# A change to a kernel

A Trainium2 kernel in raw Bass. Each change is traced through the code before it is run; then its result is given, and at the end why.

## The inputs

From the reference program:

~~~python
kernel_name = 'mk_gnn_resnorm_d2_gnn_r32_7e04f8'
~~~

The reference program's inputs, by name, type and shape:

~~~text
x: float32 [3125, 128]
src: int32 [53125]
dst: int32 [53125]
edge_attr_64: float32 [53125, 64]
L0_gnn_Wq: float32 [128, 128]
L0_gnn_bq: float32 [128]
L0_gnn_Wk: float32 [128, 128]
L0_gnn_bk: float32 [128]
L0_gnn_Wv: float32 [128, 128]
L0_gnn_bv: float32 [128]
L0_gnn_Wo: float32 [128, 128]
L0_gnn_bo: float32 [128]
L0_gnn_g1: float32 [128]
L0_gnn_b1: float32 [128]
L0_gnn_g2: float32 [128]
L0_gnn_b2: float32 [128]
L0_gnn_W1: float32 [128, 512]
L0_gnn_bf1: float32 [512]
L0_gnn_W2: float32 [512, 128]
L0_gnn_bf2: float32 [128]
L1_gnn_Wq: float32 [128, 128]
L1_gnn_bq: float32 [128]
L1_gnn_Wk: float32 [128, 128]
L1_gnn_bk: float32 [128]
L1_gnn_Wv: float32 [128, 128]
L1_gnn_bv: float32 [128]
L1_gnn_We: float32 [64, 128]
L1_gnn_Wskip: float32 [128, 128]
L1_gnn_bskip: float32 [128]
L1_gnn_g1: float32 [128]
L1_gnn_b1: float32 [128]
L1_gnn_g2: float32 [128]
L1_gnn_b2: float32 [128]
L1_gnn_Wf1: float32 [128, 512]
L1_gnn_bf1: float32 [512]
L1_gnn_Wf2: float32 [512, 128]
L1_gnn_bf2: float32 [128]
~~~

## The kernel

This version passes the check below. Parts that the changes do not touch are left out, as marked.

~~~python
from contextlib import ExitStack
import concourse.bass as bass
from concourse import mybir
F32 = mybir.dt.float32
BF16 = mybir.dt.bfloat16
I32 = mybir.dt.int32
U32 = mybir.dt.uint32
U8 = mybir.dt.uint8
ACT = mybir.ActivationFunctionType
ALU = mybir.AluOpType
AX = mybir.AxisListType
ds = bass.ds
# ... lines 13 to 15 left out
D = 128
H = 8
C = D // H
FF = 512
ED = 64
NB = 26
NP = NB * P
PAIRS = NB // 2
J = 16
G = 26
T = J * G
EP = T * P
CH = G * P
HALF = G // 2
UNIT = HALF * P
BIG = 3e38
EPS = 1e-5
def build(nc, a, out):
    kv_table = nc.dram_tensor("kv_table", (NP, 2 * D), F32, kind="Internal").ap()
    v_edges = nc.dram_tensor("v_edges", (P, T * D), F32, kind="Internal").ap()
    rel_dram = nc.dram_tensor("rel_dram", (G, J * P), BF16, kind="Internal").ap()
    block_dram = nc.dram_tensor("block_dram", (G, J), I32, kind="Internal").ap()
    with ExitStack() as ctx:
        def sb(name, shape, dt=F32):
            return ctx.enter_context(nc.sbuf_tensor(name, shape, dt))
        def sem(name):
            return ctx.enter_context(nc.semaphore(name))
# ... lines 43 to 47 left out
        KV = sb("KV", [P, 2, J, 2 * D])
# ... lines 49 to 86 left out
        PS = [ctx.enter_context(nc.psum_tensor(f"PS{b}", [P, 512], F32)) for b in range(8)]
# ... lines 88 to 90 left out
        kv_out = [KV[:, 0, k, :] for k in range(2)]
# ... lines 92 to 95 left out
        ea = [AG1[0:ED, hh * 8 * P:(hh + 1) * 8 * P] for hh in range(2)]
# ... lines 97 to 101 left out
        dstG = OHT[0:G, 0, :, :].rearrange("p a n -> p (a n)").bitcast(I32)
# ... lines 103 to 121 stand in the diff
        gathered = [sem(f"gathered{s}") for s in range(2)]
# ... lines 123 to 129 stand in the diff
                self.i, self.per = 0, 0
            def loop(self, i, per):
                self.base, self.n, self.i, self.per = self.base + self.n, 0, i, per
            def end(self, trips):
                assert self.n == self.per, (self.n, self.per)
                self.base, self.n, self.i, self.per = self.base + trips * self.per, 0, 0, 0
# ... lines 136 to 142 stand in the diff
            sp.dma_start(X[:, :].rearrange("p (b d) -> p b d", b=NB), a["x"].rearrange("(b p) d -> p b d", p=P)).then_inc(S["x_loaded"], 16)
            sp.dma_start(dstG.rearrange("g (j e) -> g j e", j=J),
                         a["dst"][1:EP + 1].rearrange("(j g e) -> g j e", j=J, g=G)).then_inc(S["dstg_loaded"], 16)
            sp.dma_start(dst_edge, a["dst_edge"]).then_inc(S["dste_loaded"], 16)
            sp.dma_start(dst_first[:, :], a["dst_first"].rearrange("(a t) -> a t", a=1).broadcast_to([P, T])).then_inc(S["dste_loaded"], 16)
            for h in range(H):
                sp.dma_start(dstB[h * J:(h + 1) * J, :],
                             bass.AP(a["dst"].tensor, 0, [[CH, J], [1, CH + 2]])).then_inc(S["chunks_loaded"], 16)
                sp.dma_start(srcB[h * J:(h + 1) * J, :],
                             a["src"].rearrange("(j n) -> j n", j=J)).then_inc(S["chunks_loaded"], 16)
            def w(dst, src):
                sp.dma_start(dst, src).then_inc(S["weights_loaded"], 16)
            row = lambda v: v.rearrange("(a n) -> a n", a=1)
            col = lambda v: v.rearrange("(n a) -> n a", a=1)
            for n, q in enumerate(("q", "k", "v")):
                for l in range(2):
                    w(Wp[l][:, n * D:(n + 1) * D], a[f"L{l}_gnn_W{q}"])
                    w(Bp[l][:, n * D:(n + 1) * D], row(a[f"L{l}_gnn_b{q}"]))
            w(Wp[1][:, 3 * D:4 * D], a["L1_gnn_Wskip"])
            w(Bp[1][:, 3 * D:4 * D], row(a["L1_gnn_bskip"]))
# ... lines 163 to 170 left out
                    w(bf1[l][:, c:c + 1], col(a[f"L{l}_gnn_bf1"][c * P:(c + 1) * P]))
# ... lines 172 to 178 stand in the diff
            sp.dma_start(block_row[:, :], block_dram.rearrange("g j -> (g j)").rearrange("(a n) -> a n", a=1)).then_inc(S["block_loaded"], 16)
# ... lines 180 to 209 stand in the diff
            sp.dma_start(out[full * P:N, :], Y[0:N - full * P, full * P:(full + 1) * P]).then_inc(S["out_stored"], 16)
            sp.wait_ge(S["out_stored"], 32)
        @block.gpsimd
        def _(pool):
            g = nc.gpsimd
            g.memset(ones[:, :], 1.0).then_inc(S["consts_made"], 1)
            g.memset(ident[:, :], 0.0).then_inc(S["consts_made"], 1)
# ... lines 217 to 223 stand in the diff
                   allow_small_or_imprecise_dtypes=True).then_inc(S["consts_made"], 1)
            g.iota(iota_part[:, :], pattern=[[P, 2]], base=0, channel_multiplier=1,
                   allow_small_or_imprecise_dtypes=True).then_inc(S["consts_made"], 1)
            pool.wait_ge(S["weights_loaded"], 16 * WEIGHTS)
            for l in range(2):
# ... lines 229 to 270 stand in the diff
            for l in range(2):
# ... lines 272 to 329 stand in the diff
            roots(6)
# ... lines 331 to 346 stand in the diff
            pe.wait_ge(S["weights_loaded"], 16 * WEIGHTS)
            def turn(src, base):
# ... lines 349 to 357 stand in the diff
            for l in range(2):
                Wd = (3 + l) * D
# ... lines 360 to 383 stand in the diff
                                o = PS[q4][:, jj * P:(jj + 1) * P]
                                e0 = (j % 8) * P
                                te.matmul(o, OHT[:, hh, 0, e0:e0 + P], QT[:, ds(blk, P)], start=True, stop=False)
                                last = te.matmul(o, OHT[:, hh, 1, e0:e0 + P], QT[:, ds(blk + P, P)], start=False, stop=True)
# ... lines 388 to 415 stand in the diff
                            pe.wait_ge(pv_ready[2 * st + q], i * 2 + (l * J + 2))
# ... lines 417 to 435 stand in the diff
                        if l == 0:
                            te.matmul(o, ones[:, :], bo[:, :], start=True, stop=False)
                            last = te.matmul(o, lhs, Wo[:, :], start=False, stop=True)
# ... lines 439 to 463 stand in the diff
            prep = Steps(dve, "prep_step")
            stat = Steps(dve, "stat_step")
            xc = [0]
            def scan(o, gate, data, init, op0, op1):
# ... lines 468 to 501 stand in the diff
            dve.sem_inc(S["sum1_free"], 4)
# ... lines 503 to 509 stand in the diff
            prep.run(v.tensor_tensor(rel_edge[:, :], dst_edge, dst_first[:, :], ALU.subtract))
            dve.wait_ge(S["chunks_loaded"], 16 * 2 * H)
# ... lines 512 to 515 left out
            prep.run(v.tensor_reduce(cols[:, 1:2], SAME_N[:, :], AX.X, ALU.min))
# ... lines 517 to 526 stand in the diff
            prep.run(v.scalar_tensor_tensor(LOOP1[:, :], FB[:, 1:CH + 1], 1.0, LB[:, :], ALU.is_equal, ALU.mult))
            dve.wait_ge(S["x_loaded"], 16)
            with dve.Fori(0, PAIRS) as i:
                stat.loop(i, 2)
                for k in range(2):
                    block_stats(X[:, ds(i * 256 + k * P, P)], k, i)
            stat.end(PAIRS)
            inv_std(1)
            dve.wait_ge(S["weights_loaded"], 16 * WEIGHTS)
            for l in range(2):
                soft = Steps(dve, "soft_step")
                soft.base = SOFT * l
# ... lines 539 to 563 stand in the diff
                        dve.wait_ge(gathered[s], i * 256 + 256 * (PAIRS * l + 1))
# ... lines 565 to 589 stand in the diff
                soft.run(exchange(True, 2, ALU.add, ALU.max))
                soft.run(scan(F1, ADD_P[:, :], LB[:, :], cols[:, 2:3], ALU.add, ALU.max))
                scan(rev(MB[:, :]), rev(ADD_N[:, :]), rev(F1), -BIG, ALU.add, ALU.max).then_inc(S["xc_col"], 1)
# ... lines 593 to 599 stand in the diff
                    dve.sem_inc(S["soft_step"], 1)
                    soft.n += 1
                scan(F1, SAME_P[:, :], LB[:, :], 0.0, ALU.mult, ALU.add).then_inc(S["xc_col"], 1)
                soft.run(exchange(True, 0, ALU.mult, ALU.add))
                soft.run(scan(F1, SAME_P[:, :], LB[:, :], cols[:, 2:3], ALU.mult, ALU.add))
                scan(rev(MB[:, :]), rev(SAME_N[:, :]), rev(F1), 0.0, ALU.mult, ALU.max).then_inc(S["xc_col"], 1)
                soft.run(exchange(False, 1, ALU.mult, ALU.max))
                soft.run(scan(rev(MB[:, :]), rev(SAME_N[:, :]), rev(F1), cols[:, 2:3], ALU.mult, ALU.max))
# ... lines 608 to 621 stand in the diff
                                            ALU.is_equal).then_inc(pv_ready[u], 1)
                            dve.wait_ge(v_loaded[u], i * 16 + 16 * (l * 8 + 1))
                            v4 = V4[u].rearrange("p (m h c) -> p m h c", m=HALF, h=H)
                            at = ae4[:, q * HALF:(q + 1) * HALF, :, ds(i + 8 * st, 1)].broadcast_to([P, HALF, H, C])
                            v.tensor_tensor(v4, v4, at, ALU.mult).then_inc(pv_ready[u], 1)
                        for m in range(HALF):
# ... lines 628 to 649 stand in the diff
                    stat.end(PAIRS)
                inv_std(2 if l == 0 else 4)
                with dve.Fori(0, PAIRS) as i:
# ... lines 653 to 667 stand in the diff
                    stat.end(PAIRS)
                inv_std(3 if l == 0 else 5)
            with dve.Fori(0, PAIRS) as i:
# ... lines 671 to 679 stand in the diff
                stat.end(PAIRS)
            inv_std(6)
            with dve.Fori(0, PAIRS) as i:
                for k in range(2):
                    normalise(Y[:, ds(i * 256 + k * P, P)], X, i, k).then_inc(S["out_made"], 1)
SOFT = 11
# ... lines 686 to 725 left out
~~~

## The check

Each version is built for the chip and then run in the instruction-level simulator with its race detector on. The run must end, and the outputs must be finite and agree with the reference within bounds. A version can fail by a data race, a semaphore race, a deadlock, NaN or inf, wrong values, a read of memory that it has not written, or a refusal by the build. The simulator fills memory that was never written with NaN and refuses most reads of bytes that still belong to an earlier tile. The race detector takes semaphore waits and drains, with what follows from them, as order. Queue order serves between TensorE's matmuls and transposes, except in the row-tile case below; on another engine it does not order a compute instruction's write after an earlier compute instruction's read, whatever the distance. It also counts as data races, when nothing orders them, two engines on one PSUM bank and 32-partition quadrant, reads included; two matmuls from different row tiles of one tiling mode into one bank and quadrant; and two Pool instructions in which different Q7 cores both read or both write the same 16 partitions, the cores being counted from each operand's start partition. A wait on an engine's compute instruction covers its earlier compute instructions. Most reads of SBUF or PSUM bytes last written under another tensor's name are refused, padding included.

## Change 1, to the kernel above

~~~diff
--- before.py
+++ after.py
@@ -103,19 +103,22 @@
         relG = REL[0:G, 0, :]
         blkG = OHT[0:G, 1, 0, 0:J].bitcast(I32)
         dst_edge = OHT[:, 1, 1, 0:T].bitcast(I32)
-        names = """x_loaded dstg_loaded dste_loaded chunks_loaded weights_loaded consts_made
-            rel_made rel_stored block_loaded prep_step
+        S = {n: sem(n) for n in """x_loaded dstg_loaded dste_loaded chunks_loaded weights_loaded
+            rel_stored block_loaded out_stored""".split()}
+        counts = """consts_made rel_made prep_step kv_copied kv_free v_free
+            unit_summed0 unit_summed1 unit_summed2 unit_summed3
             gather_begun rel_begun stat_step moment_step var_ready sd_ready rs_ready
             xn_ready tp_ready ht_ready proj_ready q_made x_kept
             ln_affine sum_ready att_ready res_ready hidden_ready gelu_ready ffn_ready ffn_added
-            out_made out_stored
+            out_made
             oht_ready qe_ready prod_done e_ready e_used l_ready lt_ready lb_ready f_done batch_step
             xc_col xc_row xc_scanned xc_back soft_step shifted exp_ready aet_ready aet_used
             agg_zeroed unit_step sum0_ready sum0_free sum1_ready sum1_free sum1_added act_col
             """.split()
-        S = {n: sem(n) for n in names}
+        S.update((n, sem(n)) for n in counts)
+        def done(name, n):
+            return S[name], n + 1
         kv_stored = [sem(f"kv_stored{k}") for k in range(2)]
-        kv_copied = sem("kv_copied")
         idx_loaded = [sem(f"idx_loaded{s}") for s in range(2)]
         rel_loaded = [sem(f"rel_loaded{s}") for s in range(2)]
         ea_loaded = [sem(f"ea_loaded{s}") for s in range(2)]
@@ -123,7 +126,6 @@
         v_stored = [sem(f"v_stored{s}") for s in range(2)]
         v_loaded = [sem(f"v_loaded{u}") for u in range(4)]
         pv_ready = [sem(f"pv_ready{u}") for u in range(4)]
-        unit_summed = [sem(f"unit_summed{u}") for u in range(4)]
         class Steps:
             def __init__(self, eng, name):
                 self.eng, self.s, self.base, self.n = eng, S[name], 0, 0
@@ -136,7 +138,7 @@
             def run(self, ins):
                 ins.then_inc(self.s, 1)
                 self.n += 1
-                self.eng.wait_ge(self.s, self.i * self.per + (self.base + self.n))
+                self.eng.wait_ge(self.s, self.i * self.per + (self.base + self.n + 1))
         block = ctx.enter_context(nc.Block())
         @block.sync
         def _(sp):
@@ -172,7 +174,7 @@
             for n, v in enumerate(("g1", "b1", "g2", "b2")):
                 w(gb[:, n:n + 1], col(a[f"L0_gnn_{v}"]))
                 w(GB[:, n, :], row(a[f"L1_gnn_{v}"]).broadcast_to([P, D]))
-            sp.wait_ge(S["rel_made"], 2)
+            sp.wait_ge(*done("rel_made", 2))
             sp.dma_start(rel_dram, relG).then_inc(S["rel_stored"], 16)
             sp.dma_start(block_dram, blkG).then_inc(S["rel_stored"], 16)
             sp.wait_ge(S["rel_stored"], 32)
@@ -180,30 +182,33 @@
             for l in range(2):
                 with sp.Fori(0, PAIRS) as i:
                     for k in range(2):
-                        sp.wait_ge(kv_copied, i * 2 + (l * NB + k + 1))
+                        sp.wait_ge(*done("kv_copied", i * 2 + (l * NB + k + 1)))
                         sp.dma_start(kv_table[ds(i * 256 + k * P, P), :], kv_out[k]).then_inc(kv_stored[k], 16)
+                    for k in range(2):
+                        sp.wait_ge(kv_stored[k], i * 16 + 16 * (PAIRS * l + 1))
+                        sp.sem_inc(S["kv_free"], 1)
                 with sp.Fori(0, PAIRS) as i:
                     for s in range(2):
-                        sp.wait_ge(gathered[s], i * 256 + l * 256 * PAIRS)
+                        sp.wait_ge(*done("l_ready", i * 8 + (8 * PAIRS * l + 4 * s)))
                         sp.dma_start(idx[:, s, :], a["src_batch"][ds(i * 2 + s, 1), :, :].rearrange("a p j -> (a p) j")).then_inc(idx_loaded[s], 16)
-                        sp.wait_ge(S["oht_ready"], i * 8 + 8 * PAIRS * l + (4 * s if s else 0))
+                        sp.wait_ge(*done("oht_ready", i * 8 + 8 * PAIRS * l + (4 * s if s else 0)))
                         sp.sem_inc(S["rel_begun"], 1)
                         sp.dma_start(REL[:, s, :], rel_dram[ds(i * 2 + s, 1), :].broadcast_to([P, J * P])).then_inc(rel_loaded[s], 16)
                         if l:
                             for hh in range(2):
-                                sp.wait_ge(S["e_ready"], i * 8 + 4 * s)
+                                sp.wait_ge(*done("e_ready", i * 8 + 4 * s))
                                 sp.dma_start(ea[hh], a["edge_batch"][ds(i * 2 + s, 1), :, hh * 8 * P:(hh + 1) * 8 * P]
                                              .rearrange("a p j -> (a p) j")).then_inc(ea_loaded[hh], 16)
                 for s in range(2):
                     sp.wait_ge(v_stored[s], 16 * PAIRS * (l + 1))
-                    sp.wait_ge(S["f_done"], NB * (l + 1))
+                    sp.wait_ge(*done("f_done", NB * (l + 1)))
                 with sp.Fori(0, J // 2) as i:
                     for q in range(2):
                         for st in range(2):
                             u = 2 * st + q
-                            sp.wait_ge(unit_summed[u], i + l * (J // 2))
+                            sp.wait_ge(*done(f"unit_summed{u}", i + l * (J // 2)))
                             sp.dma_start(V4[u], v_edges[:, ds(i * (G * P) + (st * (J // 2) * G + q * HALF) * P, UNIT)]).then_inc(v_loaded[u], 16)
-            sp.wait_ge(S["out_made"], NB)
+            sp.wait_ge(*done("out_made", NB))
             full = N // P
             sp.dma_start(out[0:full * P, :].rearrange("(b p) d -> p b d", p=P),
                          Y[:, 0:full * P].rearrange("p (b d) -> p b d", b=full)).then_inc(S["out_stored"], 16)
@@ -217,7 +222,7 @@
             g.memset(srow[:, :, :], 0.0).then_inc(S["consts_made"], 1)
             g.memset(FB[:, 0:1], -BIG).then_inc(S["consts_made"], 1)
             g.memset(QT[:, NP:NP + P], 0.0).then_inc(S["consts_made"], 1)
-            pool.wait_ge(S["consts_made"], 5)
+            pool.wait_ge(*done("consts_made", 5))
             g.affine_select(out=ident[:, :], in_=ident[:, :], compare_op=ALU.not_equal, fill=1.0,
                             base=0, pattern=[[-1, P]], channel_multiplier=1).then_inc(S["consts_made"], 1)
             g.iota(iota_row[:, :], pattern=[[1, P]], base=0, channel_multiplier=0,
@@ -229,42 +234,42 @@
                 if l:
                     with pool.Fori(0, PAIRS) as i:
                         for k in range(2):
-                            pool.wait_ge(S["xn_ready"], i * 2 + (2 * NB + k + 1))
+                            pool.wait_ge(*done("xn_ready", i * 2 + (2 * NB + k + 1)))
                             g.tensor_copy(X[:, ds(i * 256 + k * P, P)], xn[k]).then_inc(S["x_kept"], 1)
                 for k in range(2):
                     pool.wait_ge(kv_stored[k], 16 * PAIRS * (l + 1))
-                pool.wait_ge(S["prep_step"], 8)
+                pool.wait_ge(*done("prep_step", 8))
                 with pool.Fori(0, PAIRS) as i:
                     for s in range(2):
                         pool.wait_ge(idx_loaded[s], i * 16 + 16 * (PAIRS * l + 1))
-                        pool.wait_ge(S["l_ready"], i * 8 + 8 * PAIRS * l + (4 if s else 0))
-                        pool.wait_ge(v_stored[s], i * 16 + 16 * PAIRS * l)
+                        pool.wait_ge(*done("l_ready", i * 8 + 8 * PAIRS * l + (4 if s else 0)))
+                        pool.wait_ge(*done("v_free", i * 2 + (NB * l + s)))
                         pool.sem_inc(S["gather_begun"], 1)
                         for j in range(J):
                             g.indirect_dma_start(KV[:, s, j, :], None, kv_table,
                                                  bass.IndirectOffsetOnAxis(ap=idx[:, s, j:j + 1], axis=0)).then_inc(gathered[s], 16)
-                pool.wait_ge(S["f_done"], NB * (l + 1))
+                pool.wait_ge(*done("f_done", NB * (l + 1)))
                 for st in range(2):
                     g.memset(AGG[st][:, :], 0.0).then_inc(S["agg_zeroed"], 1)
                 if l:
                     with pool.Fori(0, PAIRS) as i:
                         for k in range(2):
-                            pool.wait_ge(S["xn_ready"], i * 2 + (3 * NB + k + 1))
-                            pool.wait_ge(S["ffn_added"], i * 2 + 2 * PAIRS)
+                            pool.wait_ge(*done("xn_ready", i * 2 + (3 * NB + k + 1)))
+                            pool.wait_ge(*done("ffn_added", i * 2 + 2 * PAIRS))
                             g.tensor_tensor(hN[k], xn[k], GB[:, 0, :], ALU.mult).then_inc(S["ln_affine"], 1)
-                            pool.wait_ge(S["ln_affine"], i * 4 + (2 * k + 1))
+                            pool.wait_ge(*done("ln_affine", i * 4 + (2 * k + 1)))
                             g.tensor_tensor(hN[k], hN[k], GB[:, 1, :], ALU.add).then_inc(S["ln_affine"], 1)
                     with pool.Fori(0, PAIRS) as i:
                         for k in range(2):
-                            pool.wait_ge(S["xn_ready"], i * 2 + (4 * NB + k + 1))
+                            pool.wait_ge(*done("xn_ready", i * 2 + (4 * NB + k + 1)))
                             g.tensor_tensor(hN[k], xn[k], GB[:, 2, :], ALU.mult).then_inc(S["ln_affine"], 1)
-                            pool.wait_ge(S["ln_affine"], i * 4 + (4 * PAIRS + 2 * k + 1))
+                            pool.wait_ge(*done("ln_affine", i * 4 + (4 * PAIRS + 2 * k + 1)))
                             g.tensor_tensor(hN[k], hN[k], GB[:, 3, :], ALU.add).then_inc(S["ln_affine"], 1)
         @block.scalar
         def _(act):
             sc = nc.scalar
             def roots(n):
-                act.wait_ge(S["var_ready"], n)
+                act.wait_ge(*done("var_ready", n))
                 sc.activation(SD[:, :], RS[:, :], ACT.Sqrt).then_inc(S["sd_ready"], 1)
             act.sem_inc(S["sum0_free"], 4)
             act.wait_ge(S["weights_loaded"], 16 * WEIGHTS)
@@ -272,58 +277,60 @@
                 if l == 0:
                     roots(1)
                 if l == 0:
-                    act.wait_ge(S["prep_step"], 8)
+                    act.wait_ge(*done("prep_step", 8))
                 with act.Fori(0, PAIRS) as i:
-                    act.wait_ge(S["tp_ready"], i + (2 * PAIRS * l + 1))
+                    act.wait_ge(*done("tp_ready", i + (2 * PAIRS * l + 1)))
                     if l == 0:
                         sc.activation(hT, PS[0][:, 0:256], ACT.Identity, bias=gb[:, 1:2], scale=gb[:, 0:1]).then_inc(S["ht_ready"], 1)
                     else:
                         sc.activation(hT, PS[0][:, 0:256], ACT.Copy).then_inc(S["ht_ready"], 1)
                     for k in range(2):
-                        act.wait_ge(S["q_made"], i * 2 + (NB * l + k + 1))
-                        act.wait_ge(kv_stored[k], i * 16 + 16 * PAIRS * l)
-                        sc.activation(kv_out[k], PS[1 + k][:, D:3 * D], ACT.Copy).then_inc(kv_copied, 1)
+                        act.wait_ge(*done("q_made", i * 2 + (NB * l + k + 1)))
+                        act.wait_ge(*done("kv_free", i * 2 + (NB * l + k)))
+                        sc.activation(kv_out[k], PS[1 + k][:, D:3 * D], ACT.Copy).then_inc(S["kv_copied"], 1)
                 with act.Fori(0, PAIRS) as i:
                     for s in range(2):
                         if l == 0:
                             act.wait_ge(gathered[s], i * 256 + 256)
                         else:
-                            act.wait_ge(S["e_used"], i * 8 + 4 * s + 4)
+                            act.wait_ge(*done("e_used", i * 8 + 4 * s + 4))
                         act.dma_start(v_edges.rearrange("p (j n) -> p j n", j=J)[:, :, ds(i * 256 + s * P, P)],
                                       KV[:, s, :, D:2 * D]).then_inc(v_stored[s], 16)
-                        act.wait_ge(S["lt_ready"], i * 2 + (NB * l + s + 1))
+                        act.wait_ge(*done("lt_ready", i * 2 + (NB * l + s + 1)))
                         sc.activation(LB[:, ds(i * 256 + s * P, P)], PS[6][:, s * P:(s + 1) * P], ACT.Copy).then_inc(S["lb_ready"], 1)
-                act.wait_ge(S["shifted"], l + 1)
+                        act.wait_ge(v_stored[s], i * 16 + 16 * (PAIRS * l + 1))
+                        act.sem_inc(S["v_free"], 1)
+                act.wait_ge(*done("shifted", l + 1))
                 sc.activation(LB[:, :], LB[:, :], ACT.Exp).then_inc(S["exp_ready"], 1)
                 for b in range(0, G, 4):
-                    act.wait_ge(S["aet_ready"], 7 * l + b // 4 + 1)
+                    act.wait_ge(*done("aet_ready", 7 * l + b // 4 + 1))
                     w_ = min(4, G - b) * P
                     sc.activation(AE[:, b * P:b * P + w_], PS[b // 4 % 4][:, 0:w_], ACT.Copy).then_inc(S["aet_used"], 1)
-                act.wait_ge(S["agg_zeroed"], 2 * (l + 1))
+                act.wait_ge(*done("agg_zeroed", 2 * (l + 1)))
                 with act.Fori(0, J // 2) as i:
                     for q in range(2):
                         for m in range(HALF):
                             n = q * HALF + m
                             if m % 4 == 0:
-                                act.wait_ge(S["sum0_ready"], i * 8 + (l * 64 + q * 4 + m // 4 + 1))
+                                act.wait_ge(*done("sum0_ready", i * 8 + (l * 64 + q * 4 + m // 4 + 1)))
                             first = act.value_load(dst_first[0:1, ds(i * G + n, 1)], min_val=0, max_val=N)
                             p = PS[m // 4][:, m % 4 * P:(m % 4 + 1) * P]
-                            act.wait_ge(S["act_col"], i * (2 * G) + (l * 16 * G + 2 * n))
+                            act.wait_ge(*done("act_col", i * (2 * G) + (l * 16 * G + 2 * n)))
                             sc.activation(QT[:, ds(first, 1)], p[:, 0:1], ACT.Identity, bias=QT[:, ds(first, 1)]).then_inc(S["act_col"], 1)
                             sc.activation(QT[:, ds(first + 1, P - 1)], p[:, 1:P], ACT.Copy).then_inc(S["act_col"], 1)
                             if m % 4 == 3 or m == HALF - 1:
-                                act.wait_ge(S["act_col"], i * (2 * G) + (l * 16 * G + 2 * n + 2))
+                                act.wait_ge(*done("act_col", i * (2 * G) + (l * 16 * G + 2 * n + 2)))
                                 act.sem_inc(S["sum0_free"], 1)
                 roots(2 if l == 0 else 4)
                 with act.Fori(0, PAIRS) as i:
-                    act.wait_ge(S["tp_ready"], i + (PAIRS * (2 * l + 1) + 1))
+                    act.wait_ge(*done("tp_ready", i + (PAIRS * (2 * l + 1) + 1)))
                     if l == 0:
                         sc.activation(hT, PS[0][:, 0:256], ACT.Identity, bias=gb[:, 3:4], scale=gb[:, 2:3]).then_inc(S["ht_ready"], 1)
                     else:
                         sc.activation(hT, PS[0][:, 0:256], ACT.Copy).then_inc(S["ht_ready"], 1)
                     for c in range(4):
                         if c % 2 == 0:
-                            act.wait_ge(S["hidden_ready"], i * 2 + (2 * PAIRS * l + c // 2 + 1))
+                            act.wait_ge(*done("hidden_ready", i * 2 + (2 * PAIRS * l + c // 2 + 1)))
                         sc.activation(gT[:, c, :], PS[1 + c // 2][:, c % 2 * 256:(c % 2 + 1) * 256], ACT.Gelu,
                                       bias=bf1[l][:, c:c + 1]).then_inc(S["gelu_ready"], 1)
                 roots(3 if l == 0 else 5)
@@ -331,16 +338,18 @@
         @block.tensor
         def _(pe):
             te = nc.tensor
+            for n in counts:
+                pe.sem_inc(S[n], 1)
             xc = [0]
             def exchange(col, part):
                 xc[0] += 1
-                pe.wait_ge(S["xc_col"], xc[0])
+                pe.wait_ge(*done("xc_col", xc[0]))
                 te.matmul(PS[7][0:1, 0:P], col, ident[:, :], start=True, stop=True).then_inc(S["xc_row"], 1)
-                pe.wait_ge(S["xc_scanned"], xc[0])
+                pe.wait_ge(*done("xc_scanned", xc[0]))
                 te.matmul(PS[7][:, P:P + 1], part, ones[0:1, 0:1], start=True, stop=True).then_inc(S["xc_back"], 1)
             fwd, bwd = srow[0:1, 0, 0:P], srow[0:1, 1, 1:P + 1]
-            pe.wait_ge(S["consts_made"], 8)
-            pe.wait_ge(S["prep_step"], 6)
+            pe.wait_ge(*done("consts_made", 8))
+            pe.wait_ge(*done("prep_step", 6))
             te.matmul(PS[7][0:1, 0:P], cols[:, 0:1], ident[:, :], start=True, stop=True)
             te.matmul(PS[7][0:1, P:2 * P], cols[:, 1:2], ident[:, :], start=True, stop=True).then_inc(S["xc_row"], 1)
             exchange(FB[:, CH:CH + 1], fwd)
@@ -349,9 +358,9 @@
                 def body(i):
                     for k in range(2):
                         if src is xn:
-                            pe.wait_ge(S["xn_ready"], i * 2 + (base[0] + k + 1))
+                            pe.wait_ge(*done("xn_ready", i * 2 + (base[0] + k + 1)))
                         else:
-                            pe.wait_ge(S["ln_affine"], i * 4 + (2 * k + 2))
+                            pe.wait_ge(*done("ln_affine", i * 4 + (2 * k + 2)))
                         last = te.transpose(PS[0][:, k * P:(k + 1) * P], src[k], ident[:, :])
                     last.then_inc(S["tp_ready"], 1)
                 return body
@@ -360,24 +369,24 @@
                 t = turn(xn, [2 * NB * l])
                 with pe.Fori(0, PAIRS) as i:
                     t(i)
-                    pe.wait_ge(S["ht_ready"], i + (2 * PAIRS * l + 1))
-                    pe.wait_ge(S["q_made"], i * 2 + NB * l)
-                    pe.wait_ge(kv_copied, i * 2 + NB * l)
+                    pe.wait_ge(*done("ht_ready", i + (2 * PAIRS * l + 1)))
+                    pe.wait_ge(*done("q_made", i * 2 + NB * l))
+                    pe.wait_ge(*done("kv_copied", i * 2 + NB * l))
                     for k in range(2):
                         te.matmul(PS[1 + k][:, 0:Wd], ones[:, :], Bp[l][:, :], start=True, stop=False)
                         te.matmul(PS[1 + k][:, 0:Wd], hT[:, k * P:(k + 1) * P], Wp[l][:, :], start=False, stop=True).then_inc(S["proj_ready"], 1)
                 pe.wait_ge(S["block_loaded"], 16)
-                pe.wait_ge(S["q_made"], NB * (l + 1))
-                pe.wait_ge(kv_copied, NB * (l + 1))
+                pe.wait_ge(*done("q_made", NB * (l + 1)))
+                pe.wait_ge(*done("kv_copied", NB * (l + 1)))
                 with pe.Fori(0, PAIRS) as i:
                     for s in range(2):
                         for q4 in range(4):
                             hh = q4 // 2
                             if q4 % 2 == 0:
-                                pe.wait_ge(S["oht_ready"], i * 8 + (8 * PAIRS * l + 4 * s + 2 * hh + 2))
+                                pe.wait_ge(*done("oht_ready", i * 8 + (8 * PAIRS * l + 4 * s + 2 * hh + 2)))
                                 if l:
                                     pe.wait_ge(ea_loaded[hh], i * 32 + 16 * (s + 1))
-                            pe.wait_ge(S["prod_done"], i * 8 + 8 * PAIRS * l + 4 * s)
+                            pe.wait_ge(*done("prod_done", i * 8 + 8 * PAIRS * l + 4 * s))
                             for jj in range(4):
                                 j = 4 * q4 + jj
                                 blk = pe.value_load(block_row[0:1, ds(i * 2 * J + s * J + j, 1)], min_val=0, max_val=NP - P)
@@ -388,28 +397,28 @@
                             last.then_inc(S["qe_ready"], 1)
                             if l:
                                 if q4 >= 2:
-                                    pe.wait_ge(S["e_used"], i * 8 + (4 * s + q4 - 1))
+                                    pe.wait_ge(*done("e_used", i * 8 + (4 * s + q4 - 1)))
                                 else:
-                                    pe.wait_ge(S["e_used"], i * 8 + 4 * s)
+                                    pe.wait_ge(*done("e_used", i * 8 + 4 * s))
                                 for jj in range(4):
                                     e0 = ((4 * q4 + jj) % 8) * P
                                     last = te.matmul(PS[4 + q4 % 2][:, jj * P:(jj + 1) * P], ea[hh][:, e0:e0 + P], We[:, :], start=True, stop=True)
                                 last.then_inc(S["e_ready"], 1)
-                        pe.wait_ge(S["l_ready"], i * 8 + (8 * PAIRS * l + 4 * s + 4))
-                        pe.wait_ge(S["lb_ready"], i * 2 + NB * l + (1 if s else 0))
+                        pe.wait_ge(*done("l_ready", i * 8 + (8 * PAIRS * l + 4 * s + 4)))
+                        pe.wait_ge(*done("lb_ready", i * 2 + NB * l + (1 if s else 0)))
                         te.transpose(PS[6][:, s * P:(s + 1) * P], Ls[s], ident[:, :]).then_inc(S["lt_ready"], 1)
                 exchange(FB[:, CH:CH + 1], fwd)
                 exchange(MB[:, 0:1], bwd)
                 exchange(FB[:, CH:CH + 1], fwd)
                 exchange(MB[:, 0:1], bwd)
-                pe.wait_ge(S["soft_step"], SOFT * (l + 1))
+                pe.wait_ge(*done("soft_step", SOFT * (l + 1)))
                 for b in range(0, G, 4):
                     if b >= 16:
-                        pe.wait_ge(S["aet_used"], 7 * l + b // 4 - 3)
+                        pe.wait_ge(*done("aet_used", 7 * l + b // 4 - 3))
                     for n in range(b, min(b + 4, G)):
                         last = te.transpose(PS[b // 4 % 4][:, (n - b) * P:(n - b + 1) * P], LB[:, n * P:(n + 1) * P], ident[:, :])
                     last.then_inc(S["aet_ready"], 1)
-                pe.wait_ge(S["aet_used"], 7 * (l + 1))
+                pe.wait_ge(*done("aet_used", 7 * (l + 1)))
                 with pe.Fori(0, J // 2) as i:
                     for q in range(2):
                         for st in range(2):
@@ -417,19 +426,19 @@
                         for b in range(4):
                             for st in range(2):
                                 u = 2 * st + q
-                                pe.wait_ge(S[f"sum{st}_free"], i * 8 + (l * 64 + q * 4 + b + 1))
+                                pe.wait_ge(*done(f"sum{st}_free", i * 8 + (l * 64 + q * 4 + b + 1)))
                                 for m in range(4 * b, min(4 * b + 4, HALF)):
                                     last = te.matmul(PS[4 * st + b][:, m % 4 * P:(m % 4 + 1) * P],
                                                      V4[u][:, m * P:(m + 1) * P], OH4[u][:, m * P:(m + 1) * P], start=True, stop=True)
                                 last.then_inc(S[f"sum{st}_ready"], 1)
                         for st in range(2):
-                            pe.wait_ge(S[f"sum{st}_ready"], i * 8 + (l * 64 + q * 4 + 4))
-                            pe.sem_inc(unit_summed[2 * st + q], 1)
+                            pe.wait_ge(*done(f"sum{st}_ready", i * 8 + (l * 64 + q * 4 + 4)))
+                            pe.sem_inc(S[f"unit_summed{2 * st + q}"], 1)
                 for st in range(2):
-                    pe.wait_ge(S[f"sum{st}_free"], 64 * (l + 1) + 4)
+                    pe.wait_ge(*done(f"sum{st}_free", 64 * (l + 1) + 4))
                 with pe.Fori(0, PAIRS) as i:
-                    pe.wait_ge(S["sum_ready"], i + (PAIRS * l + 1))
-                    pe.wait_ge(S["res_ready"], i + PAIRS * l)
+                    pe.wait_ge(*done("sum_ready", i + (PAIRS * l + 1)))
+                    pe.wait_ge(*done("res_ready", i + PAIRS * l))
                     for k in range(2):
                         o = PS[0][:, k * P:(k + 1) * P]
                         lhs = agg_pair[:, k * P:(k + 1) * P]
@@ -439,25 +448,25 @@
                         else:
                             last = te.transpose(o, lhs, ident[:, :])
                     last.then_inc(S["att_ready"], 1)
-                pe.wait_ge(S["res_ready"], PAIRS * (l + 1))
+                pe.wait_ge(*done("res_ready", PAIRS * (l + 1)))
                 t = turn(xn if l == 0 else hN, [NB])
                 with pe.Fori(0, PAIRS) as i:
                     t(i)
-                    pe.wait_ge(S["ht_ready"], i + (PAIRS * (2 * l + 1) + 1))
-                    pe.wait_ge(S["gelu_ready"], i * 4 + 4 * PAIRS * l)
+                    pe.wait_ge(*done("ht_ready", i + (PAIRS * (2 * l + 1) + 1)))
+                    pe.wait_ge(*done("gelu_ready", i * 4 + 4 * PAIRS * l))
                     for c in range(4):
                         last = te.matmul(PS[1 + c // 2][:, c % 2 * 256:(c % 2 + 1) * 256], W1[l][:, c * P:(c + 1) * P], hT, start=True, stop=True)
                         if c % 2:
                             last.then_inc(S["hidden_ready"], 1)
-                    pe.wait_ge(S["gelu_ready"], i * 4 + (4 * PAIRS * l + 4))
-                    pe.wait_ge(S["ffn_added"], i * 2 + 2 * PAIRS * l)
+                    pe.wait_ge(*done("gelu_ready", i * 4 + (4 * PAIRS * l + 4)))
+                    pe.wait_ge(*done("ffn_added", i * 2 + 2 * PAIRS * l))
                     for k in range(2):
                         o = PS[3][:, k * P:(k + 1) * P]
                         te.matmul(o, ones[:, :], bf2[l][:, :], start=True, stop=False)
                         for c in range(4):
                             last = te.matmul(o, gT[:, c, k * P:(k + 1) * P], W2[l][:, c, :], start=False, stop=(c == 3))
                     last.then_inc(S["ffn_ready"], 1)
-                pe.wait_ge(S["ffn_added"], 2 * PAIRS * (l + 1))
+                pe.wait_ge(*done("ffn_added", 2 * PAIRS * (l + 1)))
         @block.vector
         def _(dve):
             v = nc.vector
@@ -468,34 +477,34 @@
                 return v.tensor_tensor_scan(o, gate, data, init, op0, op1)
             def exchange(forward, gate, op0, op1):
                 xc[0] += 1
-                dve.wait_ge(S["xc_row"], xc[0] + 1)
+                dve.wait_ge(*done("xc_row", xc[0] + 1))
                 if forward:
                     scan(srow[0:1, 0, 1:P + 1], grow[0:1, gate, :], PS[7][0:1, 0:P], 0.0, op0, op1).then_inc(S["xc_scanned"], 1)
                 else:
                     scan(srow[0:1, 1, 0:P][:, ::-1], grow[0:1, gate, ::-1], PS[7][0:1, 0:P][:, ::-1], 0.0, op0, op1).then_inc(S["xc_scanned"], 1)
-                dve.wait_ge(S["xc_back"], xc[0])
+                dve.wait_ge(*done("xc_back", xc[0]))
                 return v.tensor_copy(cols[:, 2:3], PS[7][:, P:P + 1])
             def block_stats(src, k, i):
                 dve.wait_ge(S["x_loaded"], 16)
                 v.bn_stats(BN[:, ds(i * 2 + k, 1), :].rearrange("p a c -> p (a c)"), src).then_inc(S["stat_step"], 1)
                 stat.n += 1
             def inv_std(n):
-                dve.wait_ge(S["stat_step"], stat.base)
+                dve.wait_ge(*done("stat_step", stat.base))
                 even, odd = BN[:, :, 1], BN[:, :, 4]
                 v.tensor_tensor(MEAN[:, :], even, odd, ALU.add).then_inc(S["moment_step"], 1)
                 v.tensor_tensor(SD[:, :], even, odd, ALU.subtract).then_inc(S["moment_step"], 1)
                 v.tensor_tensor(RS[:, :], BN[:, :, 2], BN[:, :, 5], ALU.add).then_inc(S["moment_step"], 1)
-                dve.wait_ge(S["moment_step"], 7 * n - 4)
+                dve.wait_ge(*done("moment_step", 7 * n - 4))
                 v.tensor_scalar(MEAN[:, :], MEAN[:, :], 0.5, None, ALU.mult).then_inc(S["moment_step"], 1)
                 v.scalar_tensor_tensor(SD[:, :], SD[:, :], 0.25, SD[:, :], ALU.mult, ALU.mult).then_inc(S["moment_step"], 1)
                 v.tensor_scalar(RS[:, :], RS[:, :], 1.0 / D, EPS, ALU.mult, ALU.add).then_inc(S["moment_step"], 1)
-                dve.wait_ge(S["moment_step"], 7 * n - 1)
+                dve.wait_ge(*done("moment_step", 7 * n - 1))
                 v.tensor_tensor(RS[:, :], RS[:, :], SD[:, :], ALU.add).then_inc(S["moment_step"], 1)
-                dve.wait_ge(S["moment_step"], 7 * n)
+                dve.wait_ge(*done("moment_step", 7 * n))
                 dve.sem_inc(S["var_ready"], 1)
-                dve.wait_ge(S["sd_ready"], n)
+                dve.wait_ge(*done("sd_ready", n))
                 v.reciprocal(RS[:, :], SD[:, :]).then_inc(S["rs_ready"], 1)
-                dve.wait_ge(S["rs_ready"], n)
+                dve.wait_ge(*done("rs_ready", n))
             def normalise(o, src, i, k):
                 return v.tensor_scalar(o, src[:, ds(i * 256 + k * P, P)], MEAN[:, ds(i * 2 + k, 1)], RS[:, ds(i * 2 + k, 1)],
                                        ALU.subtract, ALU.mult)
@@ -503,7 +512,7 @@
             dve.wait_ge(S["dstg_loaded"], 16)
             g3 = dstG.rearrange("g (j e) -> g j e", j=J)
             v.tensor_scalar(blkG, g3[:, :, 0], 7, 7, ALU.logical_shift_right, ALU.logical_shift_left).then_inc(S["rel_made"], 1)
-            dve.wait_ge(S["rel_made"], 1)
+            dve.wait_ge(*done("rel_made", 1))
             v.tensor_tensor(relG.rearrange("g (j e) -> g j e", j=J), g3, blkG.unsqueeze(2).broadcast_to([G, J, P]), ALU.subtract)\
                 .then_inc(S["rel_made"], 1)
             dve.wait_ge(S["dste_loaded"], 32)
@@ -517,10 +526,10 @@
             prep.run(v.tensor_scalar(ADD_P[:, :], SAME_P[:, :], 1.0, BIG, ALU.subtract, ALU.mult))
             prep.run(v.tensor_scalar(ADD_N[:, :], SAME_N[:, :], 1.0, BIG, ALU.subtract, ALU.mult))
             prep.run(v.tensor_tensor(LB[:, :], srcB, here, ALU.is_equal))
-            dve.wait_ge(S["xc_row"], 1)
+            dve.wait_ge(*done("xc_row", 1))
             prep.run(v.tensor_copy(grow[:, 0:2, :].rearrange("a b n -> a (b n)"), PS[7][0:1, 0:2 * P]))
             prep.run(v.tensor_scalar(grow[:, 2:4, :], grow[:, 0:2, :], 1.0, BIG, ALU.subtract, ALU.mult))
-            dve.wait_ge(S["consts_made"], 8)
+            dve.wait_ge(*done("consts_made", 8))
             scan(FB[:, 1:CH + 1], SAME_P[:, :], LB[:, :], 0.0, ALU.mult, ALU.add).then_inc(S["xc_col"], 1)
             prep.run(exchange(True, 0, ALU.mult, ALU.add))
             prep.run(scan(FB[:, 1:CH + 1], SAME_P[:, :], LB[:, :], cols[:, 2:3], ALU.mult, ALU.add))
@@ -539,25 +548,25 @@
                 with dve.Fori(0, PAIRS) as i:
                     for k in range(2):
                         if l:
-                            dve.wait_ge(S["x_kept"], i * 2)
-                            dve.wait_ge(S["batch_step"], i * 2)
+                            dve.wait_ge(*done("x_kept", i * 2))
+                            dve.wait_ge(*done("batch_step", i * 2))
                         normalise(xn[k], X, i, k).then_inc(S["xn_ready"], 1)
                     for k in range(2):
-                        dve.wait_ge(S["proj_ready"], i * 2 + (NB * l + k + 1))
+                        dve.wait_ge(*done("proj_ready", i * 2 + (NB * l + k + 1)))
                         at = ds(i * 256 + k * P, P)
                         if l:
                             v.tensor_tensor(Y[:, at], PS[1 + k][:, 3 * D:4 * D], xn[k], ALU.add).then_inc(S["batch_step"], 1)
                         v.tensor_scalar(QT[:, at], PS[1 + k][:, 0:D], 0.25, None, ALU.mult).then_inc(S["q_made"], 1)
                 if l:
-                    dve.wait_ge(S["batch_step"], NB)
-                    dve.wait_ge(S["x_kept"], NB)
+                    dve.wait_ge(*done("batch_step", NB))
+                    dve.wait_ge(*done("x_kept", NB))
                 dve.wait_ge(S["rel_stored"], 32)
                 with dve.Fori(0, PAIRS) as i:
                     for s in range(2):
                         g0 = i * 256 + s * P
                         dve.wait_ge(rel_loaded[s], i * 16 + 16 * (PAIRS * l + 1))
                         for hh in range(2):
-                            dve.wait_ge(S["qe_ready"], i * 8 + 8 * PAIRS * l + 4 * s)
+                            dve.wait_ge(*done("qe_ready", i * 8 + 8 * PAIRS * l + 4 * s))
                             for nf in range(2):
                                 v.tensor_scalar(OHT[:, hh, nf, :], REL[:, s, hh * 8 * P:(hh + 1) * 8 * P], iota_part[:, nf:nf + 1], None,
                                                 ALU.is_equal).then_inc(S["oht_ready"], 1)
@@ -565,25 +574,25 @@
                         for q4 in range(4):
                             kk = KV[:, s, 4 * q4:4 * q4 + 4, 0:D]
                             if l:
-                                dve.wait_ge(S["e_ready"], i * 8 + (4 * s + q4 + 1))
+                                dve.wait_ge(*done("e_ready", i * 8 + (4 * s + q4 + 1)))
                                 ep = PS[4 + q4 % 2][:, :].rearrange("p (j d) -> p j d", j=4)
                                 vv = KV[:, s, 4 * q4:4 * q4 + 4, D:2 * D]
                                 v.tensor_tensor(kk, kk, ep, ALU.add).then_inc(S["batch_step"], 1)
                                 v.tensor_tensor(vv, vv, ep, ALU.add).then_inc(S["e_used"], 1)
-                                dve.wait_ge(S["batch_step"], i * 8 + (NB + 4 * s + q4 + 1))
-                            dve.wait_ge(S["qe_ready"], i * 8 + (8 * PAIRS * l + 4 * s + q4 + 1))
+                                dve.wait_ge(*done("batch_step", i * 8 + (NB + 4 * s + q4 + 1)))
+                            dve.wait_ge(*done("qe_ready", i * 8 + (8 * PAIRS * l + 4 * s + q4 + 1)))
                             pr = prod[q4 % 2]
                             v.tensor_tensor(pr.rearrange("p (j d) -> p j d", j=4), kk, PS[q4][:, :].rearrange("p (j d) -> p j d", j=4),
                                             ALU.mult).then_inc(S["prod_done"], 1)
-                            dve.wait_ge(S["prod_done"], i * 8 + (8 * PAIRS * l + 4 * s + q4 + 1))
+                            dve.wait_ge(*done("prod_done", i * 8 + (8 * PAIRS * l + 4 * s + q4 + 1)))
                             if q4 == 0:
-                                dve.wait_ge(S["lt_ready"], i * 2 + NB * l)
+                                dve.wait_ge(*done("lt_ready", i * 2 + NB * l))
                             v.tensor_reduce(Ls[s].rearrange("p (h j) -> p j h", h=H)[:, 4 * q4:4 * q4 + 4, :],
                                             pr.rearrange("p (j h c) -> p j h c", j=4, h=H), AX.X, ALU.add).then_inc(S["l_ready"], 1)
-                        dve.wait_ge(S["lb_ready"], i * 2 + (NB * l + s + 1))
-                        dve.wait_ge(S["f_done"], i * 2 + NB * l + (1 if s else 0))
+                        dve.wait_ge(*done("lb_ready", i * 2 + (NB * l + s + 1)))
+                        dve.wait_ge(*done("f_done", i * 2 + NB * l + (1 if s else 0)))
                         scan(FB[:, ds(g0 + 1, P)], ADD_P[:, ds(g0, P)], LB[:, ds(g0, P)], FB[:, ds(g0, 1)], ALU.add, ALU.max).then_inc(S["f_done"], 1)
-                dve.wait_ge(S["f_done"], NB * (l + 1))
+                dve.wait_ge(*done("f_done", NB * (l + 1)))
                 dve.sem_inc(S["xc_col"], 1)
                 F1 = FB[:, 1:CH + 1]
                 rev = lambda x: x[:, ::-1]
@@ -593,7 +602,7 @@
                 soft.run(exchange(False, 3, ALU.add, ALU.max))
                 soft.run(scan(rev(MB[:, :]), rev(ADD_N[:, :]), rev(F1), cols[:, 2:3], ALU.add, ALU.max))
                 v.tensor_tensor(LB[:, :], LB[:, :], MB[:, :], ALU.subtract).then_inc(S["shifted"], 1)
-                dve.wait_ge(S["exp_ready"], l + 1)
+                dve.wait_ge(*done("exp_ready", l + 1))
                 if l == 0:
                     soft.run(v.scalar_tensor_tensor(LB[:, :], LOOP1[:, :], 1.0, LB[:, :], ALU.add, ALU.mult))
                 else:
@@ -608,14 +617,14 @@
                 soft.run(v.reciprocal(MB[:, :], MB[:, :]))
                 soft.run(v.tensor_tensor(LB[:, :], LB[:, :], MB[:, :], ALU.mult))
                 assert soft.n == SOFT
-                dve.wait_ge(S["aet_used"], 7 * (l + 1))
-                dve.wait_ge(S["agg_zeroed"], 2 * (l + 1))
+                dve.wait_ge(*done("aet_used", 7 * (l + 1)))
+                dve.wait_ge(*done("agg_zeroed", 2 * (l + 1)))
                 ae4 = AE[:, :].rearrange("p (g h j) -> p g h j", g=G, h=H)
                 with dve.Fori(0, J // 2) as i:
                     for q in range(2):
                         for st in range(2):
                             u = 2 * st + q
-                            dve.wait_ge(unit_summed[u], i + l * (J // 2))
+                            dve.wait_ge(*done(f"unit_summed{u}", i + l * (J // 2)))
                             v.tensor_tensor(OH4[u].rearrange("p (m n) -> p m n", m=HALF),
                                             iota_row[:, :].unsqueeze(1).broadcast_to([P, HALF, P]),
                                             rel_edge[:, ds(i * G + (st * 8 * G + q * HALF), HALF)].unsqueeze(2).broadcast_to([P, HALF, P]),
@@ -628,22 +637,22 @@
                             n = q * HALF + m
                             first = dve.value_load(dst_first[0:1, ds(i * G + 8 * G + n, 1)], min_val=0, max_val=N)
                             if m % 4 == 0:
-                                dve.wait_ge(S["sum1_ready"], i * 8 + (l * 64 + q * 4 + m // 4 + 1))
-                            dve.wait_ge(S["sum1_added"], i * G + (l * 8 * G + n))
+                                dve.wait_ge(*done("sum1_ready", i * 8 + (l * 64 + q * 4 + m // 4 + 1)))
+                            dve.wait_ge(*done("sum1_added", i * G + (l * 8 * G + n)))
                             at = AG1[:, ds(first, P)]
                             v.tensor_tensor(at, at, PS[4 + m // 4][:, m % 4 * P:(m % 4 + 1) * P], ALU.add).then_inc(S["sum1_added"], 1)
                             if m % 4 == 3 or m == HALF - 1:
-                                dve.wait_ge(S["sum1_added"], i * G + (l * 8 * G + n + 1))
+                                dve.wait_ge(*done("sum1_added", i * G + (l * 8 * G + n + 1)))
                                 dve.sem_inc(S["sum1_free"], 1)
                 for st in range(2):
-                    dve.wait_ge(S[f"sum{st}_free"], 64 * (l + 1) + 4)
+                    dve.wait_ge(*done(f"sum{st}_free", 64 * (l + 1) + 4))
                 with dve.Fori(0, PAIRS) as i:
                     at = ds(i * 256, 256)
-                    dve.wait_ge(S["att_ready"], i + PAIRS * l)
+                    dve.wait_ge(*done("att_ready", i + PAIRS * l))
                     v.tensor_tensor(agg_pair, QT[:, at], AG1[:, at], ALU.add).then_inc(S["sum_ready"], 1)
-                    dve.wait_ge(S["att_ready"], i + (PAIRS * l + 1))
+                    dve.wait_ge(*done("att_ready", i + (PAIRS * l + 1)))
                     v.tensor_tensor(Y[:, at], PS[0][:, 0:256], (Y if l else X)[:, at], ALU.add).then_inc(S["res_ready"], 1)
-                    dve.wait_ge(S["res_ready"], i + (PAIRS * l + 1))
+                    dve.wait_ge(*done("res_ready", i + (PAIRS * l + 1)))
                     stat.loop(i, 2)
                     for k in range(2):
                         block_stats(Y[:, ds(i * 256 + k * P, P)], k, i)
@@ -653,15 +662,15 @@
                     for k in range(2):
                         normalise(xn[k], Y, i, k).then_inc(S["xn_ready"], 1)
                     at = ds(i * 256, 256)
-                    dve.wait_ge(S["ffn_ready"], i + (PAIRS * l + 1))
+                    dve.wait_ge(*done("ffn_ready", i + (PAIRS * l + 1)))
                     if l == 0:
                         v.tensor_tensor(Y[:, at], PS[3][:, 0:256], Y[:, at], ALU.add).then_inc(S["ffn_added"], 1)
-                        dve.wait_ge(S["ffn_added"], i * 2 + 1)
+                        dve.wait_ge(*done("ffn_added", i * 2 + 1))
                         v.tensor_tensor(X[:, at], X[:, at], Y[:, at], ALU.add).then_inc(S["ffn_added"], 1)
-                        dve.wait_ge(S["ffn_added"], i * 2 + 2)
+                        dve.wait_ge(*done("ffn_added", i * 2 + 2))
                     else:
                         v.tensor_tensor(Y[:, at], PS[3][:, 0:256], TMP[:, 256:512], ALU.add).then_inc(S["ffn_added"], 2)
-                        dve.wait_ge(S["ffn_added"], i * 2 + (2 * PAIRS + 2))
+                        dve.wait_ge(*done("ffn_added", i * 2 + (2 * PAIRS + 2)))
                     stat.loop(i, 2)
                     for k in range(2):
                         block_stats((Y if l else X)[:, ds(i * 256 + k * P, P)], k, i)
@@ -671,9 +680,9 @@
                 for k in range(2):
                     normalise(xn[k], Y, i, k).then_inc(S["xn_ready"], 1)
                 at = ds(i * 256, 256)
-                dve.wait_ge(S["ln_affine"], i * 4 + (4 * PAIRS + 4))
+                dve.wait_ge(*done("ln_affine", i * 4 + (4 * PAIRS + 4)))
                 v.tensor_tensor(X[:, at], X[:, at], TMP[:, 256:512], ALU.add).then_inc(S["batch_step"], 1)
-                dve.wait_ge(S["batch_step"], i + (NB + 8 * PAIRS + 1))
+                dve.wait_ge(*done("batch_step", i + (NB + 8 * PAIRS + 1)))
                 stat.loop(i, 2)
                 for k in range(2):
                     block_stats(X[:, ds(i * 256 + k * P, P)], k, i)
~~~

### Trace

1. Hunks in order.
 - Names: `S` is split into DMA-style names and `counts`. `kv_free`, `v_free`, `unit_summed0..3` and `kv_copied` join `counts`. `done(name, n)` returns `S[name], n + 1`.
 - `Steps.run`: waits for one more.
 - sync: `rel_made`, `kv_copied`, `oht_ready`, `e_ready`, `f_done`, `unit_summed`, `out_made` waits go through `done`. A second `k` loop waits `kv_stored[k]` and increments `kv_free`. The `gathered[s]` wait before the index load becomes an `l_ready` wait.
 - gpsimd: waits go through `done`. The `v_stored[s]` slot wait becomes `v_free`.
 - scalar: the `kv_stored[k]` wait before the `kv_out[k]` copy becomes `kv_free`. The `s` loop gains a `v_stored[s]` wait and a `v_free` increment.
 - tensor: `for n in counts: pe.sem_inc(S[n], 1)` at the top. Waits go through `done`, and `unit_summed` comes from `S`.
 - vector: waits go through `done`. No buffer, shape or operand changes in any hunk.

2. Names. `unit_summed{u}` is created by the four names in `counts`, read by SP and DVE with `f"unit_summed{u}"` and incremented by PE under the same form. `kv_copied` is `S["kv_copied"]` in the ACT increment, and SP and PE reach it through `done`. `out_stored` stays in the unbiased list and its wait stays 32. `rel_stored` and `block_loaded` also stay unbiased and are waited on directly. Only two semaphores are added in net, `kv_free` and `v_free`, and they do not press the 256 per core.

3. The bias of 1. Could a wait for n+1 be met by n+1 real increments before PE's bias arrives? On `consts_made`, Pool makes 5 memset increments and waits for 6, so all five and the bias are needed. PE and DVE then wait for 9 = 8 + 1, again every increment. On `rel_made`, DVE makes one and waits for 2, and SP waits for 3 = 2 + 1.

4. `prep_step`: the first `run` makes 1 and waits for 2, so DVE cannot go past it without the bias. Later, DVE waits `done("xc_row", 1)`, value 2. Both of those counts come from PE, the second from a matmul that stands after the whole bias loop and after PE's wait on `consts_made`. Every later DVE increment is therefore after all biases. `var_ready` is incremented by DVE after that point, so `act.wait_ge(*done("var_ready", 1))` at 2 places ACT after them too.

5. The increments at program start: ACT's `sum0_free` by 4 and DVE's `sum1_free` by 4. PE's first wait is `i * 8 + (l * 64 + q * 4 + b + 1)` + 1 = 2. PE has already added 1 in its own stream, so it needs the 4 and nothing else can meet it. At q=1, b=0 it is 6 = 1 + 4 + 1, one real free. These counts agree.

6. Projection loop, l=0, i=0. DVE makes `xn_ready` twice. PE waits 2 and then 3, transposes and posts `tp_ready` = 2. ACT waits `done("tp_ready", 1)` = 2 and writes `hT`, so `ht_ready` = 2. PE waits `ht_ready` 2, `q_made` 1 and `kv_copied` 1, all met, and projects both k. DVE posts `q_made` 2, then 3.

7. ACT at k=0 waits `done("q_made", 1)` = 2, met, and `done("kv_free", i * 2 + (NB * l + k))` = 0 + 1 = 1, met by the bias. It copies to `kv_out[0]`, and `kv_copied` becomes 2. At k=1 the `q_made` wait is 3, met. The `kv_free` wait is n = 0 + 0 + 1, value 2. Who brings `kv_free` from 1 to 2?

8. The only printed increment besides the bias is SP's `sp.sem_inc(S["kv_free"], 1)`. It stands in the second `for k` loop, after the first one has finished. In that first loop, k=0 waits `done("kv_copied", 1)` = 2, met, and starts the store. At k=1 it waits `done("kv_copied", 2)` = 3. `kv_copied` stands at 2, and its third count is the completion of ACT's k=1 copy.

9. So ACT's k=1 copy waits for `kv_free` 2. SP gives that only after `kv_copied` 3, and `kv_copied` 3 is that same ACT copy. Could PE or Pool free it? PE adds 1 to `kv_free` once, at the top. Pool at l=0 waits on `kv_stored[k]` for 16 * PAIRS and increments neither semaphore. PE at i=1 waits for `kv_copied` 3 as well. DVE can pass `normalise` for i=1 at l=0 but stops at `proj_ready`. Nothing remains that can move. The old wait, `kv_stored[k]` ≥ i*16, was 0 for both k at i=0, so it had no such cycle.

10. Does the order of requirements depend on timing? No. At i=0 the required free count is 0 for k=0 and 1 for k=1, while SP yields its first free only after both copies. The two DMA completions do not matter, because the second store is never issued.

11. Remaining places, briefly. `v_free` has the same form, i*2 + NB*l + s. At i=0, s=1 Pool needs one ACT increment. ACT gives it inside the same `s` loop at s=0, after `gathered[0]`, `lt_ready` 2 and `v_stored[0]` 16, none of which needs the s=1 gather. That is serial but not a cycle. The `idx` reload at i=1, s=0 waits `l_ready` ≥ 9, after DVE has waited for `gathered[0]` in full, so the offsets have been read.

12. Weighing. The data movement keeps its order, and the bias arithmetic holds wherever it was tested. The `kv_free` cycle between ACT and SP in the first trip of layer 0 is certain on every schedule and comes before any gather or output. No race was found in the preparation phase that would come first. The forecast is a hang: ACT, SP, PE and DVE stop in the first pair of blocks.

Verdict before the run: it deadlocks (chance of passing: 3 in 100).

### Result

The version deadlocked.

~~~text
DeadlockException: Deadlock detected!
simulate(): machine quiescent with 6 timeline(s) still parked — deadlock:
  Core 0: SP waits for ACT, ACT waits for SP.
  The program has branches, so an instruction said to be still to come may never run.
  Core 0: SP is stuck at I-7522 (FusedRegOps, just before kernel.py:186): kv_copied (Sem111) is 2 and must be >= 3. ACT I-765 (Activation, kernel.py:290) adds 1 on each pass of its loop, and ACT is stuck in that loop at I-770; 3 more instructions would add to it.
  Core 0: ACT is stuck at I-770 (Activation, kernel.py:290): kv_free (Sem112) is 1 and must be >= 2. SP I-148 (EventSemaphore, just after kernel.py:186) would add 1, but comes 3 instructions after I-7522, where SP is stuck; 3 more instructions would add to it.
  Core 0: PL is stuck at I-390 (EventSemaphore, just after kernel.py:230): kv_stored0 (Sem167) is 16 and must be >= 208. SP I-132 (DMACopy, kernel.py:186) adds 16 on each pass of its loop, and SP is stuck in that loop at I-7522; 1 more instruction would add to it.
  Core 0: PE is stuck at I-2733 (RegisterAlu, just before kernel.py:376): ht_ready (Sem127) is 2 and must be >= 3. ACT I-756 (Activation, kernel.py:284) adds 1 on each pass of its loop, and ACT is stuck in that loop at I-770; 3 more instructions would add to it.
  Core 0: DVE is stuck at I-5230 (RegisterAlu, just before kernel.py:559): proj_ready (Sem128) is 3 and must be >= 4. PE I-2737 (Matmult, kernel.py:377) adds 1 on each pass of its loop, and PE is stuck in that loop at I-2733; 3 more instructions would add to it.
~~~

## Trying a fix

Steps 7 to 10 already found this cycle: ACT's k=1 copy wants `kv_free` 2 while SP, parked at `kv_copied` 3, gives nothing until both copies exist. The repair must ask only for frees of earlier trips, so `+ k` goes; SP's order stays.

~~~diff
--- before.py
+++ after.py
@@ -287,5 +287,5 @@
                     for k in range(2):
                         act.wait_ge(*done("q_made", i * 2 + (NB * l + k + 1)))
-                        act.wait_ge(*done("kv_free", i * 2 + (NB * l + k)))
+                        act.wait_ge(*done("kv_free", i * 2 + NB * l))
                         sc.activation(kv_out[k], PS[1 + k][:, D:3 * D], ACT.Copy).then_inc(S["kv_copied"], 1)
                 with act.Fori(0, PAIRS) as i:
~~~

Each trip now needs `i * 2 + NB * l` frees, all from earlier trips, plus the bias. SP gives two per trip after both stores have landed, so neither `kv_out` buffer is overwritten while it is read, and layer 1 starts at NB. The `v_free` wait keeps its `+ s`, because ACT frees each half within its own pass. The risk is a later semaphore race, hidden so far, from the bias or the replaced waits; none shows in the printed order. Chance of passing: 86 in 100.

The patched version passed the check.

The run confirms that dropping `+ k` breaks the cycle (simulator only; the patched version was not run on a chip). It cures the fault and keeps the shared counter. The k=0 wait keeps the value that change 1 gave it: from the second trip of layer 0 on, k=0 also waits for the store that `kv_stored[1]` counts, which the kernel before the change did not ask. One phrase of the forecast is false: "after both stores have landed"; SP's first free follows `kv_stored[0]` alone. The `+ s` of the `v_free` wait could be dropped likewise; no run tested that.

## Why change 1 failed

The deciding rule, from the code: before a copy into `kv_out[k]`, the counter may be asked only for frees that follow stores of earlier trips. The frees come k=0 first, so k=1 needs all `i * 2 + NB * l` and k=0 one fewer. The kernel before the change waited on `kv_stored[k]` at `i * 16 + 16 * PAIRS * l`, which is 0 on the first trip of layer 0. On a chip the same waits can never be satisfied; the Trainium skill's page on debugging hangs lists that as a cause, so it would hang (not run).

The trace in hindsight. The forecast was right, and steps 7 to 9 decided it. One slip in step 9: "PE at i=1 waits for `kv_copied` 3 as well". That wait exists with value 3, but PE never reaches it: PE stops at `ht_ready`, which stands earlier in the loop. The cycle is unaffected. Step 12 has a second slip: it stops ACT, SP, PE and DVE all "in the first pair of blocks". Only ACT and SP stop there; PE and DVE stand in their second trip, where step 9 had put them. Step 9's readings of DVE at `proj_ready` and of Pool's wait for 16 * PAIRS are confirmed. The failing run stopped before the places of step 11; the patched version ran through them and passed, which bears out that `v_free` forms no cycle, and the bias arithmetic of steps 3 to 6 held to the end as well. No step rested on left-out lines.

To carry over. When a per-slot wait on a store is replaced by one shared counter of freed slots, work out the counter's required value for every slot on the first trip, and check that the engine that increments it does not first need the very copy that waits.
